# A change to a kernel

A Trainium2 kernel in raw Bass. Each change is traced through the code before it is run; then its result is given, and at the end why.

## The inputs

The reference program's inputs, by name, type and shape:

~~~text
L0_attn_x: float32 [32, 256, 128]
L0_attn_ln_w: float32 [128]
L0_attn_ln_b: float32 [128]
L0_attn_wq: float32 [16, 128, 8]
L0_attn_wk: float32 [16, 128, 8]
L0_attn_wv: float32 [16, 128, 8]
L0_attn_wo: float32 [128, 128]
L0_ffn_W: float32 [128, 128]
L0_ffn_b: float32 [128]
L0_ffn_lora_down: float32 [4, 100]
L0_ffn_lora_up: float32 [50, 4]
L0_ffn_down_aux: float32 [100, 128]
L0_ffn_up_aux: float32 [128, 50]
~~~

## The kernel

This version passes the check below. Parts that the changes do not touch are left out, as marked.

~~~python
from contextlib import ExitStack
import concourse.bass as bass
from concourse import mybir
F32 = mybir.dt.float32
BF16 = mybir.dt.bfloat16
ALU = mybir.AluOpType
ACT = mybir.ActivationFunctionType
P = 128
BATCHES, SEQ, D = 32, 256, 128
HEADS = 16
HD = D // HEADS
NB = SEQ // P
PARTS = 3
PART_ROWS = PARTS * HD
SPLIT_ROWS = PARTS * PART_ROWS
MAX_PARTS = 2
SCORE_ROWS = SPLIT_ROWS + MAX_PARTS
GROUP = 4
GROUPS = HEADS // GROUP
HALF = HEADS // 2
VW = P // GROUP
PW = SEQ + P
EPS = 1e-5
SCALE = float(HD) ** -0.5
LOWEST = -3.0e38
RING = 3
FIRST, LAST = -3, BATCHES + 2
LOOP_FROM = 4
LOOP_TO = LOOP_FROM + (BATCHES - 4 - LOOP_FROM) // RING * RING
RANK, DDIM, UDIM = 4, 100, 50
class Iteration:
    def __init__(self, eng, base, u, cache):
        self.eng, self.base, self.u, self.cache = eng, base, u, cache
        self.static = isinstance(base, int)
    def runs(self, offset):
        return not self.static or 0 <= self.base + self.u + offset < BATCHES
    def batch(self, offset):
        return self.base + (self.u + offset)
    def ring(self, offset):
        return ((self.base if self.static else LOOP_FROM) + self.u + offset) % RING
    def done(self, offset, per=1):
        c = self.u + offset + 1
        if self.static:
            return max(0, per * (self.base + c))
        if (c, per) not in self.cache:
            self.cache[c, per] = self.eng.snap((self.base + c) * per if per > 1 else self.base + c)
        return self.cache[c, per]
def iterate(eng, step):
    for it in range(FIRST, LOOP_FROM):
        step(Iteration(eng, it, 0, {}))
    with eng.Fori(LOOP_FROM, LOOP_TO - RING + 1, RING) as base:
        cache = {}
        for u in range(RING):
            step(Iteration(eng, base, u, cache))
    for it in range(LOOP_TO, LAST + 1):
        step(Iteration(eng, it, 0, {}))
def build(nc, x, ln_w, ln_b, wq, wk, wv, wo, w_t, bias, down_t, up_t, down_aux, up_aux_t, out):
    with ExitStack() as ctx:
        def sb(name, shape, dt=F32):
            return ctx.enter_context(nc.sbuf_tensor(name, shape, dt))
        def sem(name):
            return ctx.enter_context(nc.semaphore(name))
        def sems(name, n):
            return [sem(f"{name}{i}") for i in range(n)]
        max_bank = [ctx.enter_context(nc.psum_tensor(f"max_bank{i}", [P, 512], F32)) for i in range(2)]
        score_bank = [ctx.enter_context(nc.psum_tensor(f"score_bank{i}", [P, 512], F32)) for i in range(2)]
        pv_bank = [ctx.enter_context(nc.psum_tensor(f"pv_bank{i}", [P, 512], F32)) for i in range(2)]
        bank6 = ctx.enter_context(nc.psum_tensor("bank6", [P, 512], F32))
        bank7 = ctx.enter_context(nc.psum_tensor("bank7", [P, 512], F32))
        ident = sb("ident", [P, P])
# ... lines 71 to 73 left out
        wq_s, wk_s, wv_s, wo_s = (sb(n, [P, D]) for n in ("wq_s", "wk_s", "wv_s", "wo_s"))
        wf_s = sb("wf_s", [P, D])
# ... lines 76 to 83 left out
        xa = sb("xa", [P, NB, D])
        power = sb("power", [P, NB])
        st1, mv1, ve1, rs1 = sb("st1", [P, NB, 6]), sb("mv1", [P, NB, 2]), sb("ve1", [P, NB]), sb("rs1", [P, NB])
        xhat = sb("xhat", [P, NB, D])
        yT = sb("yT", [P, SEQ])
# ... lines 89 to 95 left out
        mT = [sb(f"mT{i}", [MAX_PARTS * HALF, SEQ], BF16) for i in range(2)]
        probs = sb("probs", [P, HEADS, 2 * SEQ])
        pv_s = [sb(f"pv_s{i}", [P, SEQ]) for i in range(2)]
        rden = sb("rden", [P, NB, GROUP])
        attn = sb("attn", [P, NB, D])
        attnT = sb("attnT", [P, SEQ])
        xr = sb("xr", [P, NB, D])
        z = sb("z", [P, NB, D])
        st2, mv2, ve2, rs2 = sb("st2", [P, NB, 6]), sb("mv2", [P, NB, 2]), sb("ve2", [P, NB]), sb("rs2", [P, NB])
        nm2 = sb("nm2", [P, NB])
        x1 = sb("x1", [P, NB, D])
        x1b = sb("x1b", [P, NB, D])
        x1T = sb("x1T", [P, SEQ])
        f = sb("f", [P, NB, D])
        st3, mv3, ve3, rs3 = sb("st3", [P, NB, 6]), sb("mv3", [P, NB, 2]), sb("ve3", [P, NB]), sb("rs3", [P, NB])
        y = sb("y", [P, NB, D])
        q_rows = nc.dram_tensor("q_rows", [(PART_ROWS + MAX_PARTS) * HEADS, SEQ], BF16).ap()
        k_rows = nc.dram_tensor("k_rows", [(2 * PARTS - 1) * P, SEQ], BF16).ap()
# ... lines 114 to 117 left out
        s_low = sem("low_rank_product")
        s_lowc = sem("low_rank_copied")
        s_xa, s_xr, s_st = sem("xa_loaded"), sem("xr_loaded"), sem("y_stored")
        s_ve1, s_ve2, s_ve3 = (sem(f"variance_plus_eps{i}") for i in (1, 2, 3))
        s_stat1, s_mv1, s_rs1, s_xhat = sem("stats1"), sem("mean_var1"), sem("rstd1"), sem("xhat_ready")
        s_xT, s_yT = sem("xT_in_bank6"), sem("yT_ready")
        s_qk, s_p1, s_rest, s_p2, s_p3 = (sem("qk_in_bank6"), sem("parts1_ready"), sem("rest_ready"),
# ... lines 125 to 127 left out
        s_v, s_vx = sem("v_in_bank6"), sem("v_ext_ready")
        s_mscore, s_mread = sems("max_scores_in_bank_h", HEADS), sems("row_max_of_h", HEADS)
        s_mp1, s_mp2 = sems("max_part1_", 2), sems("max_part2_", 2)
        s_mTp, s_mT = sems("maxT_in_bank", 2), sems("maxT_ready", 2)
        s_mrow = sems("max_rows_loaded", 2)
        s_score, s_exp = sems("scores_in_bank_h", HEADS), sems("exp_of_h", HEADS)
        s_mask = sems("probs_masked_group", GROUPS)
        s_pv, s_pvs = sems("pv_in_bank_group", GROUPS), sems("pv_copied_group", GROUPS)
        s_ot, s_rden, s_norm = sems("pvT_in_bank7_group", GROUPS), sems("rden_group", GROUPS), sems("attn_group", GROUPS)
        s_aT, s_aTs = sem("attnT_in_bank7"), sem("attnT_ready")
        s_wo, s_z = sem("out_in_bank7"), sem("z_ready")
        s_stat2, s_mv2, s_rs2, s_nm2, s_x1 = sem("stats2"), sem("mean_var2"), sem("rstd2"), sem("shift2"), sem("x1_ready")
        s_x1b, s_x1T, s_x1Ts = sem("x1_plus_bias"), sem("x1T_in_bank6"), sem("x1T_ready")
        s_ff, s_f = sem("linear_in_bank6"), sem("f_ready")
        s_stat3, s_mv3, s_rs3, s_y = sem("stats3"), sem("mean_var3"), sem("rstd3"), sem("y_ready")
        weights = [(wq_s, wq), (wk_s, wk), (wv_s, wv), (wo_s, wo), (w_raw, w_t), (lnw_s, ln_w), (lnb_s, ln_b),
                   (bias_row, bias), (down_s, down_t), (up_s, up_t), (daux_s, down_aux), (uaux_s, up_aux_t)]
        N_W = 16 * len(weights)
        N_CONST = 7
        EXPAND = 16 * 2 * PARTS
        STORES = 16 * 3
        MAX_ROWS = 16 * MAX_PARTS
        s_passed = {e: sem(f"waits_passed_{e}") for e in ("sp", "pool", "dve")}
        def alone(eng, name):
            eng.sem_inc(s_passed[name], 1)
        block = ctx.enter_context(nc.Block())
        def rows(dram, batch):
            return dram[bass.ds(batch, 1), :, :].rearrange("o (n p) d -> p (o n) d", p=P)
        @block.sync
        def _(sp):
# ... lines 158 to 182 left out
            def step(it):
                if it.runs(0):
                    max_rows(it, 1, 0)
                if it.runs(-3):
                    sp.wait_ge(s_y, it.done(-3))
                    sp.dma_start(rows(out, it.batch(-3)), y[:, :, :]).then_inc(s_st, 16)
                if it.runs(2):
                    sp.wait_ge(s_expand, it.done(1, EXPAND))
                    alone(sp, "sp")
                    sp.wait_ge(s_p3, it.done(2))
                    store_parts(it)
                    sp.wait_ge(s_score[HEADS - 1], it.done(-1))
                    alone(sp, "sp")
                    sp.wait_ge(s_stored, it.done(2, STORES))
                    expand(it)
                if it.runs(1):
                    max_rows(it, 0, 1)
                if it.runs(4):
                    sp.wait_ge(s_xhat, it.done(3))
                    sp.dma_start(xa[:, :, :], rows(x, it.batch(4))).then_inc(s_xa, 16)
                if it.runs(0):
                    sp.wait_ge(s_z, it.done(-1))
                    sp.dma_start(xr[:, :, :], rows(x, it.batch(0))).then_inc(s_xr, 16)
            iterate(sp, step)
            sp.wait_ge(s_st, 16 * BATCHES)
        @block.gpsimd
        def _(pool):
# ... lines 210 to 222 left out
            def split_max(it, half, offset):
                pool.wait_ge(s_mread[half * HALF + HALF - 1], it.done(offset))
                pool.wait_ge(s_mTp[half], it.done(offset - 1))
                alone(pool, "pool")
                pool.tensor_copy(mpart[half][:, :, 0, :], rowmax[half][:, :, :]).then_inc(s_mp1[half], 1)
                pool.wait_ge(s_mp1[half], it.done(offset))
                pool.tensor_tensor(mpart[half][:, :, 1, :], rowmax[half][:, :, :], mpart[half][:, :, 0, :],
                                   ALU.subtract).then_inc(s_mp2[half], 1)
            def mask(it, group, offset):
                for h in range(GROUP * group, GROUP * group + GROUP):
                    pool.wait_ge(s_exp[h], it.done(offset))
                alone(pool, "pool")
                t = probs[:, GROUP * group:GROUP * group + GROUP, :].rearrange("p h (c s) -> p (h c) s", s=SEQ)[:, :, 0:P]
                pool.affine_select(out=t, in_=t, compare_op=ALU.is_ge, fill=0.0, base=0,
                                   pattern=[[0, GROUP * NB], [1, P]], channel_multiplier=-1)\
                    .then_inc(s_mask[group], 1)
            def rstd(it, ve, rs, added, signal, offset):
                pool.wait_ge(added, it.done(offset))
                pool.tensor_tensor(rs[:, :], ve[:, :], power[:, :], ALU.pow).then_inc(signal, 1)
            def normalise(it, source, stats, scale, target, ready, offset):
                for n in range(NB):
                    ins = pool.tensor_scalar(target[:, n, :], source[:, n, :], stats[:, n, 0:1], scale[:, n:n + 1],
                                             ALU.subtract, ALU.mult)
                ins.then_inc(ready, 1)
            def step(it):
                if it.runs(0):
                    split_max(it, 1, 0)
                if it.runs(-1):
                    mask(it, GROUPS - 1, -1)
                if it.runs(-2):
                    rstd(it, ve2, rs2, s_ve2, s_rs2, -2)
                if it.runs(-3):
                    rstd(it, ve3, rs3, s_ve3, s_rs3, -3)
                    pool.wait_ge(s_rs3, it.done(-3))
                    pool.wait_ge(s_st, it.done(-4, 16))
                    alone(pool, "pool")
                    normalise(it, f, mv3, rs3, y, s_y, -3)
                if it.runs(0):
                    mask(it, 0, 0)
                if it.runs(2):
                    pool.wait_ge(s_p2, it.done(2))
                    pool.tensor_tensor(parts[:, 2, :, :], rest[:, :, :], parts[:, 1, :, :],
                                       ALU.subtract).then_inc(s_p3, 1)
                if it.runs(-2):
                    pool.wait_ge(s_x1, it.done(-2))
                    pool.wait_ge(s_f, it.done(-3))
                    pool.tensor_tensor(x1b[:, :, :], x1[:, :, :],
                                       bias_s[:, :].rearrange("p (o d) -> p o d", o=1).to_broadcast([P, NB, D]),
                                       ALU.add).then_inc(s_x1b, 1)
                if it.runs(1):
                    split_max(it, 0, 1)
                if it.runs(0):
                    mask(it, 1, 0)
                if it.runs(3):
                    rstd(it, ve1, rs1, s_ve1, s_rs1, 3)
                    pool.wait_ge(s_rs1, it.done(3))
                    pool.wait_ge(s_xT, it.done(2))
                    alone(pool, "pool")
                    normalise(it, xa, mv1, rs1, xhat, s_xhat, 3)
                if it.runs(0):
                    mask(it, 2, 0)
            iterate(pool, step)
        @block.scalar
        def _(act):
            def bank6_and_7(it, h):
# ... lines 288 to 291 left out
                        .then_inc(s_yT, 1)
                if h == 1 and it.runs(-1):
                    copy_pv(it, 2, -1)
                if h == 6 and it.runs(-2):
                    act.wait_ge(s_rs2, it.done(-2))
                    act.wait_ge(s_nm2, it.done(-2))
                    act.wait_ge(s_x1T, it.done(-3))
                    act.wait_ge(s_x1b, it.done(-3))
                    for n in range(NB):
                        ins = act.activation(x1[:, n, :], z[:, n, :], ACT.Identity, bias=nm2[:, n:n + 1],
                                             scale=rs2[:, n:n + 1])
                    ins.then_inc(s_x1, 1)
                if h == 3 and it.runs(2):
                    act.wait_ge(s_qk, it.done(2))
                    act.wait_ge(s_stored, it.done(1, STORES))
                    act.activation(parts[:, 0, :, :], bank6[:, :].rearrange("p (a s) -> p a s", a=2), ACT.Copy)\
                        .then_inc(s_p1, 1)
                if h == 4 and it.runs(0):
                    copy_maxT(it, 1, 0, bank7)
                if h == 5 and it.runs(-1):
                    copy_pv(it, 3, -1)
                if h == 5 and it.runs(2):
                    act.wait_ge(s_rest, it.done(2))
                    act.activation(parts[:, 1, :, :], rest[:, :, :], ACT.Copy).then_inc(s_p2, 1)
                if h == 6 and it.runs(2):
                    act.wait_ge(s_v, it.done(2))
                    act.wait_ge(s_pv[GROUPS - 1], it.done(-1))
                    act.wait_ge(s_const2, 2)
                    act.activation(v_ext[it.ring(2)][:, :, :, 0:HD],
                                   bank6[:, 0:SEQ].rearrange("p (n h e) -> p n h e", n=NB, h=HEADS), ACT.Copy)\
                        .then_inc(s_vx, 1)
                if h == 9 and it.runs(-2):
                    act.wait_ge(s_x1T, it.done(-2))
                    act.wait_ge(s_ff, it.done(-3))
                    act.activation(x1T[:, :], bank6[:, 0:SEQ], ACT.Copy).then_inc(s_x1Ts, 1)
                if h == 9 and it.runs(0):
                    copy_pv(it, 0, 0)
                if h == 10 and it.runs(-1):
                    act.wait_ge(s_aT, it.done(-1))
                    act.wait_ge(s_wo, it.done(-2))
                    act.activation(attnT[:, :], bank7[:, 0:SEQ], ACT.Copy).then_inc(s_aTs, 1)
                if h == 12 and it.runs(1):
                    copy_maxT(it, 0, 1, bank6)
                if h == 13 and it.runs(0):
                    copy_pv(it, 1, 0)
            def copy_pv(it, group, offset):
                act.wait_ge(s_pv[group], it.done(offset))
                act.wait_ge(s_ot[(group + 2) % GROUPS], it.done(offset if group >= 2 else offset - 1))
                act.activation(pv_s[group % 2][:, :], pv_bank[group % 2][:, 0:SEQ], ACT.Copy)\
                    .then_inc(s_pvs[group], 1)
            def copy_maxT(it, half, offset, bank):
                act.wait_ge(s_mTp[half], it.done(offset))
                act.wait_ge(s_mrow[half], it.done(offset - 1, MAX_ROWS))
                act.activation(mT[half][:, :], bank[:, :].bitcast(BF16)[0:MAX_PARTS * HALF, 0:SEQ], ACT.Copy)\
                    .then_inc(s_mT[half], 1)
            def step(it):
                for h in range(HEADS):
                    if it.runs(0):
                        act.wait_ge(s_score[h], it.done(0))
                        act.wait_ge(s_pv[h // GROUP], it.done(-1))
                        act.activation(probs[:, h, 0:PW], score_bank[h % 2][:, 0:PW], ACT.Exp, scale=SCALE)\
                            .then_inc(s_exp[h], 1)
                    bank6_and_7(it, h)
# ... lines 355 to 357 left out
        def _(dve):
# ... lines 359 to 377 left out
            def stats(source, st, signal):
                for n in range(NB):
                    ins = dve.bn_stats(st[:, n, :], source[:, n, :])
                ins.then_inc(signal, 1)
            def aggregate(st, mv, signal):
                for n in range(NB):
                    ins = dve.bn_aggr(mv[:, n, :], st[:, n, :])
                ins.then_inc(signal, 1)
            def add_eps(mv, ve, signal):
                dve.tensor_scalar(ve[:, :], mv[:, :, 1:2].rearrange("p n o -> p (n o)"), EPS, None, ALU.add)\
                    .then_inc(signal, 1)
            def pvT():
                return bank7[:, 0:SEQ].rearrange("p (n g w) -> p n g w", n=NB, g=GROUP)
            def reciprocal(it, group, offset):
                dve.wait_ge(s_ot[group], it.done(offset))
                dve.reciprocal(rden[:, :, :], pvT()[:, :, :, HD]).then_inc(s_rden[group], 1)
            def divide(it, group, offset):
                dve.wait_ge(s_rden[group], it.done(offset))
                if group == 0:
                    dve.wait_ge(s_aT, it.done(offset - 1))
                o = attn[:, :, group * GROUP * HD:(group + 1) * GROUP * HD].rearrange("p n (g e) -> p n g e", g=GROUP)
                dve.tensor_tensor(o, pvT()[:, :, :, 0:HD],
                                  rden[:, :, :].rearrange("p n (g o) -> p n g o", o=1).to_broadcast([P, NB, GROUP, HD]),
                                  ALU.mult).then_inc(s_norm[group], 1)
            NORMS = {6: (2, -1), 8: (3, -1), 12: (0, 0), 0: (1, -1)}
            def side(it, h):
                if h == 0 and it.runs(-2):
                    dve.wait_ge(s_stat2, it.done(-2))
                    alone(dve, "dve")
                    aggregate(st2, mv2, s_mv2)
                if h == 1 and it.runs(-3):
                    dve.wait_ge(s_mv3, it.done(-3))
                    add_eps(mv3, ve3, s_ve3)
                if h == 1 and it.runs(-2):
                    dve.wait_ge(s_mv2, it.done(-2))
                    add_eps(mv2, ve2, s_ve2)
                if h == 4 and it.runs(-2):
                    dve.wait_ge(s_rs2, it.done(-2))
                    dve.scalar_tensor_tensor(out=nm2[:, :], in0=mv2[:, :, 0:1].rearrange("p n o -> p (n o)"), scalar=-1.0,
                                             in1=rs2[:, :], op0=ALU.mult, op1=ALU.mult).then_inc(s_nm2, 1)
                if h == 4 and it.runs(2):
                    dve.wait_ge(s_p1, it.done(2))
                    dve.wait_ge(s_p3, it.done(1))
                    dve.tensor_tensor(rest[:, :, :], bank6[:, :].rearrange("p (a s) -> p a s", a=2),
                                      parts[:, 0, :, :], ALU.subtract).then_inc(s_rest, 1)
                if h == 8 and it.runs(3):
                    dve.wait_ge(s_xa, it.done(3, 16))
                    stats(xa, st1, s_stat1)
                if h == 9 and it.runs(3):
                    dve.wait_ge(s_stat1, it.done(3))
                    alone(dve, "dve")
                    aggregate(st1, mv1, s_mv1)
                if h == 10 and it.runs(3):
                    dve.wait_ge(s_mv1, it.done(3))
                    add_eps(mv1, ve1, s_ve1)
                if h == 14 and it.runs(-2):
                    dve.wait_ge(s_ff, it.done(-2))
                    dve.wait_ge(s_x1b, it.done(-2))
                    dve.wait_ge(s_y, it.done(-3))
                    dve.tensor_tensor(f[:, :, :], bank6[:, 0:SEQ].rearrange("p (n d) -> p n d", n=NB), x1b[:, :, :],
                                      ALU.add).then_inc(s_f, 1)
                if h == 15 and it.runs(-2):
                    dve.wait_ge(s_f, it.done(-2))
                    stats(f, st3, s_stat3)
                if h == 14 and it.runs(-1):
                    dve.wait_ge(s_wo, it.done(-1))
                    dve.wait_ge(s_xr, it.done(-1, 16))
                    dve.wait_ge(s_x1, it.done(-2))
                    dve.scalar_tensor_tensor(out=z[:, :, :], in0=xr[:, :, :], scalar=2.0,
                                             in1=bank7[:, 0:SEQ].rearrange("p (n d) -> p n d", n=NB),
                                             op0=ALU.mult, op1=ALU.add).then_inc(s_z, 1)
                if h == 0 and it.runs(-3):
                    dve.wait_ge(s_stat3, it.done(-3))
                    alone(dve, "dve")
                    aggregate(st3, mv3, s_mv3)
                if h == 15 and it.runs(-1):
                    dve.wait_ge(s_z, it.done(-1))
                    stats(z, st2, s_stat2)
            def step(it):
                for h in range(HEADS):
                    group, offset = NORMS.get(h, (None, 0))
                    if group is not None and it.runs(offset):
                        reciprocal(it, group, offset)
                    if it.runs(1):
                        half, c = h // HALF, h % HALF
                        dve.wait_ge(s_mscore[h], it.done(1))
                        if c == 0:
                            dve.wait_ge(s_mp2[half], it.done(0))
                        alone(dve, "dve")
                        for n, (a, b) in enumerate(((0, P), (P, PW))):
                            ins = dve.tensor_tensor_reduce(max_bank[h % 2][:, a:b], max_bank[h % 2][:, a:b],
                                                           causal[:, SEQ - (b - a):SEQ], 1.0, LOWEST, ALU.add, ALU.max,
                                                           rowmax[half][:, n, c:c + 1])
                        ins.then_inc(s_mread[h], 1)
                    if group is not None and it.runs(offset):
                        divide(it, group, offset)
                    side(it, h)
            iterate(dve, step)
        @block.tensor
        def _(pe):
# ... lines 478 to 506 left out
            def pv(it, group, offset, n):
                r = it.ring(offset)
                if n == 0:
                    pe.wait_ge(s_mask[group], it.done(offset))
                    pe.wait_ge(s_pvs[(group + 2) % GROUPS], it.done(offset if group >= 2 else offset - 1))
                    if group == 0:
                        pe.wait_ge(s_vx, it.done(offset))
                for g in range(GROUP):
# ... lines 515 to 518 left out
                                    start=(n == 0), stop=(n == NB - 1), skip_group_check=True)
                if n == NB - 1:
                    ins.then_inc(s_pv[group], 1)
            def transpose2(bank, source, signal):
                for n in range(NB):
                    ins = pe.transpose(bank[:, n * P:n * P + P], source(n), ident[:, :])
                ins.then_inc(signal, 1)
            def pv_transpose(it, group, offset):
                pe.wait_ge(s_pvs[group], it.done(offset))
                transpose2(bank7, lambda n: pv_s[group % 2][:, n * P:n * P + P], s_ot[group])
            def max_transpose(it, half, offset, bank):
                pe.wait_ge(s_mp2[half], it.done(offset))
                for n in range(NB):
                    ins = pe.transpose(bank[:, :].bitcast(BF16)[0:MAX_PARTS * HALF, n * P:n * P + P],
                                       mpart[half][:, n, :, :].rearrange("p a h -> p (a h)"), ident_b[:, :])
                ins.then_inc(s_mTp[half], 1)
            def in_bank6(it, h):
                if h == 0 and it.runs(2):
                    pe.wait_ge(s_f, it.done(-3))
                    pe.wait_ge(s_mT[0], it.done(0))
                    pe.wait_ge(s_vx, it.done(1))
                    pe.wait_ge(s_xhat, it.done(2))
                    transpose2(bank6, lambda n: xhat[:, n, :], s_xT)
                if h == 2 and it.runs(2):
                    pe.wait_ge(s_yT, it.done(2))
                    pe.matmul(bank6[:, 0:SEQ], wq_s[:, :], yT[:, :], start=True, stop=True)
                    pe.matmul(bank6[:, SEQ:2 * SEQ], wk_s[:, :], yT[:, :], start=True, stop=True).then_inc(s_qk, 1)
                if h == 5 and it.runs(2):
                    pe.wait_ge(s_rest, it.done(2))
                    for n in range(NB):
                        ins = pe.matmul(bank6[:, n * D:n * D + D], yT[:, n * P:n * P + P], wv_s[:, :],
                                        start=True, stop=True)
                    ins.then_inc(s_v, 1)
                if h == 8 and it.runs(-2):
                    if it.runs(2):
                        pe.wait_ge(s_vx, it.done(2))
                    else:
                        pe.wait_ge(s_mT[0], min(it.done(0), BATCHES))
                        pe.wait_ge(s_vx, BATCHES)
                        pe.wait_ge(s_f, it.done(-3))
                    pe.wait_ge(s_x1, it.done(-2))
                    transpose2(bank6, lambda n: x1[:, n, :], s_x1T)
                if h == 11 and it.runs(1):
                    pe.wait_ge(s_vx, it.done(2) if it.runs(2) else BATCHES)
                    pe.wait_ge(s_x1Ts, it.done(-2))
                    max_transpose(it, 0, 1, bank6)
                if h == 13 and it.runs(-2):
                    pe.wait_ge(s_mT[0], it.done(1) if it.runs(1) else BATCHES)
                    pe.wait_ge(s_x1Ts, it.done(-2))
                    for n in range(NB):
                        ins = pe.matmul(bank6[:, n * D:n * D + D], x1T[:, n * P:n * P + P], wf_s[:, :],
                                        start=True, stop=True)
                    ins.then_inc(s_ff, 1)
            def in_bank7(it, h):
                if h == 3 and it.runs(0):
                    pe.wait_ge(s_norm[1], it.done(-1))
                    max_transpose(it, 1, 0, bank7)
                if h == 5 and it.runs(-1):
                    pe.wait_ge(s_norm[1], it.done(-1))
                    pe.wait_ge(s_mT[1], it.done(0) if it.runs(0) else BATCHES)
                    pv_transpose(it, 2, -1)
                if h == 7 and it.runs(-1):
                    pe.wait_ge(s_norm[2], it.done(-1))
                    pv_transpose(it, 3, -1)
                if h == 9 and it.runs(-1):
                    pe.wait_ge(s_norm[3], it.done(-1))
                    transpose2(bank7, lambda n: attn[:, n, :], s_aT)
                if h == 11 and it.runs(0):
                    pe.wait_ge(s_mT[1], it.done(0))
                    pe.wait_ge(s_aTs, it.done(-1))
                    pv_transpose(it, 0, 0)
                if h == 13 and it.runs(-1):
                    pe.wait_ge(s_norm[0], it.done(0) if it.runs(0) else BATCHES)
                    pe.wait_ge(s_aTs, it.done(-1))
                    for n in range(NB):
                        ins = pe.matmul(bank7[:, n * D:n * D + D], attnT[:, n * P:n * P + P], wo_s[:, :],
                                        start=True, stop=True)
                    ins.then_inc(s_wo, 1)
                if h == 15 and it.runs(0):
                    pe.wait_ge(s_norm[0], it.done(0))
                    pe.wait_ge(s_z, it.done(-1))
                    pv_transpose(it, 1, 0)
            PVS = {3: (3, -1, 0), 4: (3, -1, 1), 7: (0, 0, 0), 8: (0, 0, 1), 11: (1, 0, 0), 12: (1, 0, 1),
                   15: (2, 0, 0), 0: (2, -1, 1)}
            def step(it):
                for h in range(HEADS):
                    if it.runs(1):
                        max_scores(it, h)
                    if it.runs(0):
                        scores(it, h)
                    if h in PVS:
                        group, offset, n = PVS[h]
                        if it.runs(offset):
                            pv(it, group, offset, n)
                    in_bank6(it, h)
                    in_bank7(it, h)
            iterate(pe, step)
def kernel(**inputs):
# ... lines 617 to 640 left out
    args = [nc.dram_tensor(k, a.shape, mybir.dt.from_np(a.dtype), kind="ExternalInput").ap() for k, a in arrays.items()]
    out = nc.dram_tensor("out", (BATCHES, SEQ, D), F32, kind="ExternalOutput").ap()
# ... lines 643 to 646 left out
~~~

## The check

Each version is built for the chip and then run in the instruction-level simulator with its race detector on. The run must end, and the outputs must be finite and agree with the reference within bounds. A version can fail by a data race, a semaphore race, a deadlock, NaN or inf, wrong values, a read of memory that it has not written, or a refusal by the build. The simulator fills memory that was never written with NaN and refuses most reads of bytes that still belong to an earlier tile.

## Change 1, to the kernel above

~~~diff
--- before.py
+++ after.py
@@ -41,7 +41,7 @@
     def done(self, offset, per=1):
         c = self.u + offset + 1
         if self.static:
-            return max(0, per * (self.base + c))
+            return per * min(max(0, self.base + c), BATCHES)
         if (c, per) not in self.cache:
             self.cache[c, per] = self.eng.snap((self.base + c) * per if per > 1 else self.base + c)
         return self.cache[c, per]
@@ -96,13 +96,13 @@
         mT = [sb(f"mT{i}", [MAX_PARTS * HALF, SEQ], BF16) for i in range(2)]
         probs = sb("probs", [P, HEADS, 2 * SEQ])
         pv_s = [sb(f"pv_s{i}", [P, SEQ]) for i in range(2)]
-        rden = sb("rden", [P, NB, GROUP])
+        rden = [sb(f"rden{i}", [P, NB, GROUP]) for i in range(2)]
         attn = sb("attn", [P, NB, D])
         attnT = sb("attnT", [P, SEQ])
         xr = sb("xr", [P, NB, D])
         z = sb("z", [P, NB, D])
         st2, mv2, ve2, rs2 = sb("st2", [P, NB, 6]), sb("mv2", [P, NB, 2]), sb("ve2", [P, NB]), sb("rs2", [P, NB])
-        nm2 = sb("nm2", [P, NB])
+        nm2, nm3 = sb("nm2", [P, NB]), sb("nm3", [P, NB])
         x1 = sb("x1", [P, NB, D])
         x1b = sb("x1b", [P, NB, D])
         x1T = sb("x1T", [P, SEQ])
@@ -118,6 +118,7 @@
         s_low = sem("low_rank_product")
         s_lowc = sem("low_rank_copied")
         s_xa, s_xr, s_st = sem("xa_loaded"), sem("xr_loaded"), sem("y_stored")
+        s_nm3 = sem("shift3")
         s_ve1, s_ve2, s_ve3 = (sem(f"variance_plus_eps{i}") for i in (1, 2, 3))
         s_stat1, s_mv1, s_rs1, s_xhat = sem("stats1"), sem("mean_var1"), sem("rstd1"), sem("xhat_ready")
         s_xT, s_yT = sem("xT_in_bank6"), sem("yT_ready")
@@ -133,7 +134,7 @@
         s_score, s_exp = sems("scores_in_bank_h", HEADS), sems("exp_of_h", HEADS)
         s_mask = sems("probs_masked_group", GROUPS)
         s_pv, s_pvs = sems("pv_in_bank_group", GROUPS), sems("pv_copied_group", GROUPS)
-        s_ot, s_rden, s_norm = sems("pvT_in_bank7_group", GROUPS), sems("rden_group", GROUPS), sems("attn_group", GROUPS)
+        s_ot, s_rden, s_norm = sems("pvT_in_bank_group", GROUPS), sems("rden_group", GROUPS), sems("attn_group", GROUPS)
         s_aT, s_aTs = sem("attnT_in_bank7"), sem("attnT_ready")
         s_wo, s_z = sem("out_in_bank7"), sem("z_ready")
         s_stat2, s_mv2, s_rs2, s_nm2, s_x1 = sem("stats2"), sem("mean_var2"), sem("rstd2"), sem("shift2"), sem("x1_ready")
@@ -183,9 +184,6 @@
             def step(it):
                 if it.runs(0):
                     max_rows(it, 1, 0)
-                if it.runs(-3):
-                    sp.wait_ge(s_y, it.done(-3))
-                    sp.dma_start(rows(out, it.batch(-3)), y[:, :, :]).then_inc(s_st, 16)
                 if it.runs(2):
                     sp.wait_ge(s_expand, it.done(1, EXPAND))
                     alone(sp, "sp")
@@ -203,6 +201,9 @@
                 if it.runs(0):
                     sp.wait_ge(s_z, it.done(-1))
                     sp.dma_start(xr[:, :, :], rows(x, it.batch(0))).then_inc(s_xr, 16)
+                if it.runs(-3):
+                    sp.wait_ge(s_y, it.done(-3))
+                    sp.dma_start(rows(out, it.batch(-3)), y[:, :, :]).then_inc(s_st, 16)
             iterate(sp, step)
             sp.wait_ge(s_st, 16 * BATCHES)
         @block.gpsimd
@@ -239,11 +240,6 @@
             def rstd(it, ve, rs, added, signal, offset):
                 pool.wait_ge(added, it.done(offset))
                 pool.tensor_tensor(rs[:, :], ve[:, :], power[:, :], ALU.pow).then_inc(signal, 1)
-            def normalise(it, source, stats, scale, target, ready, offset):
-                for n in range(NB):
-                    ins = pool.tensor_scalar(target[:, n, :], source[:, n, :], stats[:, n, 0:1], scale[:, n:n + 1],
-                                             ALU.subtract, ALU.mult)
-                ins.then_inc(ready, 1)
             def step(it):
                 if it.runs(0):
                     split_max(it, 1, 0)
@@ -251,36 +247,36 @@
                     mask(it, GROUPS - 1, -1)
                 if it.runs(-2):
                     rstd(it, ve2, rs2, s_ve2, s_rs2, -2)
-                if it.runs(-3):
-                    rstd(it, ve3, rs3, s_ve3, s_rs3, -3)
-                    pool.wait_ge(s_rs3, it.done(-3))
-                    pool.wait_ge(s_st, it.done(-4, 16))
-                    alone(pool, "pool")
-                    normalise(it, f, mv3, rs3, y, s_y, -3)
                 if it.runs(0):
                     mask(it, 0, 0)
                 if it.runs(2):
                     pool.wait_ge(s_p2, it.done(2))
                     pool.tensor_tensor(parts[:, 2, :, :], rest[:, :, :], parts[:, 1, :, :],
                                        ALU.subtract).then_inc(s_p3, 1)
+                if it.runs(1):
+                    split_max(it, 0, 1)
+                if it.runs(0):
+                    mask(it, 1, 0)
+                if it.runs(-3):
+                    rstd(it, ve3, rs3, s_ve3, s_rs3, -3)
+                if it.runs(3):
+                    rstd(it, ve1, rs1, s_ve1, s_rs1, 3)
                 if it.runs(-2):
                     pool.wait_ge(s_x1, it.done(-2))
                     pool.wait_ge(s_f, it.done(-3))
                     pool.tensor_tensor(x1b[:, :, :], x1[:, :, :],
                                        bias_s[:, :].rearrange("p (o d) -> p o d", o=1).to_broadcast([P, NB, D]),
                                        ALU.add).then_inc(s_x1b, 1)
-                if it.runs(1):
-                    split_max(it, 0, 1)
                 if it.runs(0):
-                    mask(it, 1, 0)
+                    mask(it, 2, 0)
                 if it.runs(3):
-                    rstd(it, ve1, rs1, s_ve1, s_rs1, 3)
                     pool.wait_ge(s_rs1, it.done(3))
                     pool.wait_ge(s_xT, it.done(2))
                     alone(pool, "pool")
-                    normalise(it, xa, mv1, rs1, xhat, s_xhat, 3)
-                if it.runs(0):
-                    mask(it, 2, 0)
+                    for n in range(NB):
+                        ins = pool.tensor_scalar(xhat[:, n, :], xa[:, n, :], mv1[:, n, 0:1], rs1[:, n:n + 1],
+                                                 ALU.subtract, ALU.mult)
+                    ins.then_inc(s_xhat, 1)
             iterate(pool, step)
         @block.scalar
         def _(act):
@@ -292,8 +288,7 @@
                         .then_inc(s_yT, 1)
                 if h == 1 and it.runs(-1):
                     copy_pv(it, 2, -1)
-                if h == 6 and it.runs(-2):
-                    act.wait_ge(s_rs2, it.done(-2))
+                if h == 7 and it.runs(-2):
                     act.wait_ge(s_nm2, it.done(-2))
                     act.wait_ge(s_x1T, it.done(-3))
                     act.wait_ge(s_x1b, it.done(-3))
@@ -301,39 +296,46 @@
                         ins = act.activation(x1[:, n, :], z[:, n, :], ACT.Identity, bias=nm2[:, n:n + 1],
                                              scale=rs2[:, n:n + 1])
                     ins.then_inc(s_x1, 1)
-                if h == 3 and it.runs(2):
+                if h == 4 and it.runs(2):
                     act.wait_ge(s_qk, it.done(2))
                     act.wait_ge(s_stored, it.done(1, STORES))
                     act.activation(parts[:, 0, :, :], bank6[:, :].rearrange("p (a s) -> p a s", a=2), ACT.Copy)\
                         .then_inc(s_p1, 1)
-                if h == 4 and it.runs(0):
+                if h == 3 and it.runs(0):
                     copy_maxT(it, 1, 0, bank7)
                 if h == 5 and it.runs(-1):
                     copy_pv(it, 3, -1)
-                if h == 5 and it.runs(2):
+                if h == 6 and it.runs(2):
                     act.wait_ge(s_rest, it.done(2))
                     act.activation(parts[:, 1, :, :], rest[:, :, :], ACT.Copy).then_inc(s_p2, 1)
-                if h == 6 and it.runs(2):
+                if h == 8 and it.runs(2):
                     act.wait_ge(s_v, it.done(2))
                     act.wait_ge(s_pv[GROUPS - 1], it.done(-1))
                     act.wait_ge(s_const2, 2)
                     act.activation(v_ext[it.ring(2)][:, :, :, 0:HD],
                                    bank6[:, 0:SEQ].rearrange("p (n h e) -> p n h e", n=NB, h=HEADS), ACT.Copy)\
                         .then_inc(s_vx, 1)
-                if h == 9 and it.runs(-2):
+                if h == 14 and it.runs(-2):
                     act.wait_ge(s_x1T, it.done(-2))
                     act.wait_ge(s_ff, it.done(-3))
                     act.activation(x1T[:, :], bank6[:, 0:SEQ], ACT.Copy).then_inc(s_x1Ts, 1)
                 if h == 9 and it.runs(0):
                     copy_pv(it, 0, 0)
-                if h == 10 and it.runs(-1):
+                if h == 12 and it.runs(-1):
                     act.wait_ge(s_aT, it.done(-1))
                     act.wait_ge(s_wo, it.done(-2))
                     act.activation(attnT[:, :], bank7[:, 0:SEQ], ACT.Copy).then_inc(s_aTs, 1)
-                if h == 12 and it.runs(1):
+                if h == 11 and it.runs(1):
                     copy_maxT(it, 0, 1, bank6)
                 if h == 13 and it.runs(0):
                     copy_pv(it, 1, 0)
+                if h == 15 and it.runs(-3):
+                    act.wait_ge(s_nm3, it.done(-3))
+                    act.wait_ge(s_st, it.done(-4, 16))
+                    for n in range(NB):
+                        ins = act.activation(y[:, n, :], f[:, n, :], ACT.Identity, bias=nm3[:, n:n + 1],
+                                             scale=rs3[:, n:n + 1])
+                    ins.then_inc(s_y, 1)
             def copy_pv(it, group, offset):
                 act.wait_ge(s_pv[group], it.done(offset))
                 act.wait_ge(s_ot[(group + 2) % GROUPS], it.done(offset if group >= 2 else offset - 1))
@@ -386,40 +388,68 @@
             def add_eps(mv, ve, signal):
                 dve.tensor_scalar(ve[:, :], mv[:, :, 1:2].rearrange("p n o -> p (n o)"), EPS, None, ALU.add)\
                     .then_inc(signal, 1)
-            def pvT():
-                return bank7[:, 0:SEQ].rearrange("p (n g w) -> p n g w", n=NB, g=GROUP)
+            def pvT(group):
+                return pv_bank[group % 2][:, SEQ:2 * SEQ].rearrange("p (n g w) -> p n g w", n=NB, g=GROUP)
             def reciprocal(it, group, offset):
                 dve.wait_ge(s_ot[group], it.done(offset))
-                dve.reciprocal(rden[:, :, :], pvT()[:, :, :, HD]).then_inc(s_rden[group], 1)
+                dve.reciprocal(rden[group % 2][:, :, :], pvT(group)[:, :, :, HD]).then_inc(s_rden[group], 1)
             def divide(it, group, offset):
                 dve.wait_ge(s_rden[group], it.done(offset))
                 if group == 0:
                     dve.wait_ge(s_aT, it.done(offset - 1))
                 o = attn[:, :, group * GROUP * HD:(group + 1) * GROUP * HD].rearrange("p n (g e) -> p n g e", g=GROUP)
-                dve.tensor_tensor(o, pvT()[:, :, :, 0:HD],
-                                  rden[:, :, :].rearrange("p n (g o) -> p n g o", o=1).to_broadcast([P, NB, GROUP, HD]),
+                dve.tensor_tensor(o, pvT(group)[:, :, :, 0:HD],
+                                  rden[group % 2][:, :, :].rearrange("p n (g o) -> p n g o", o=1).to_broadcast([P, NB, GROUP, HD]),
                                   ALU.mult).then_inc(s_norm[group], 1)
-            NORMS = {6: (2, -1), 8: (3, -1), 12: (0, 0), 0: (1, -1)}
+            NORMS = {4: (2, -1), 8: (3, -1), 12: (0, 0), 0: (1, -1)}
+            def shift(mv, rs, nm, signal):
+                dve.scalar_tensor_tensor(out=nm[:, :], in0=mv[:, :, 0:1].rearrange("p n o -> p (n o)"), scalar=-1.0,
+                                         in1=rs[:, :], op0=ALU.mult, op1=ALU.mult).then_inc(signal, 1)
             def side(it, h):
+                if h == 15 and it.runs(-1):
+                    dve.wait_ge(s_wo, it.done(-1))
+                    dve.wait_ge(s_xr, it.done(-1, 16))
+                    dve.wait_ge(s_x1, it.done(-2))
+                    dve.scalar_tensor_tensor(out=z[:, :, :], in0=xr[:, :, :], scalar=2.0,
+                                             in1=bank7[:, 0:SEQ].rearrange("p (n d) -> p n d", n=NB),
+                                             op0=ALU.mult, op1=ALU.add).then_inc(s_z, 1)
                 if h == 0 and it.runs(-2):
+                    dve.wait_ge(s_z, it.done(-2))
+                    stats(z, st2, s_stat2)
+                if h == 1 and it.runs(-2):
                     dve.wait_ge(s_stat2, it.done(-2))
                     alone(dve, "dve")
                     aggregate(st2, mv2, s_mv2)
-                if h == 1 and it.runs(-3):
-                    dve.wait_ge(s_mv3, it.done(-3))
-                    add_eps(mv3, ve3, s_ve3)
-                if h == 1 and it.runs(-2):
+                if h == 2 and it.runs(-2):
                     dve.wait_ge(s_mv2, it.done(-2))
                     add_eps(mv2, ve2, s_ve2)
-                if h == 4 and it.runs(-2):
+                if h == 5 and it.runs(-2):
                     dve.wait_ge(s_rs2, it.done(-2))
-                    dve.scalar_tensor_tensor(out=nm2[:, :], in0=mv2[:, :, 0:1].rearrange("p n o -> p (n o)"), scalar=-1.0,
-                                             in1=rs2[:, :], op0=ALU.mult, op1=ALU.mult).then_inc(s_nm2, 1)
-                if h == 4 and it.runs(2):
+                    shift(mv2, rs2, nm2, s_nm2)
+                if h == 5 and it.runs(2):
                     dve.wait_ge(s_p1, it.done(2))
                     dve.wait_ge(s_p3, it.done(1))
                     dve.tensor_tensor(rest[:, :, :], bank6[:, :].rearrange("p (a s) -> p a s", a=2),
                                       parts[:, 0, :, :], ALU.subtract).then_inc(s_rest, 1)
+                if h == 7 and it.runs(-3):
+                    dve.wait_ge(s_ff, it.done(-3))
+                    dve.wait_ge(s_x1b, it.done(-3))
+                    dve.wait_ge(s_y, it.done(-4))
+                    dve.tensor_tensor(f[:, :, :], bank7[:, 0:SEQ].rearrange("p (n d) -> p n d", n=NB), x1b[:, :, :],
+                                      ALU.add).then_inc(s_f, 1)
+                if h == 9 and it.runs(-3):
+                    dve.wait_ge(s_f, it.done(-3))
+                    stats(f, st3, s_stat3)
+                if h == 10 and it.runs(-3):
+                    dve.wait_ge(s_stat3, it.done(-3))
+                    alone(dve, "dve")
+                    aggregate(st3, mv3, s_mv3)
+                if h == 11 and it.runs(-3):
+                    dve.wait_ge(s_mv3, it.done(-3))
+                    add_eps(mv3, ve3, s_ve3)
+                if h == 14 and it.runs(-3):
+                    dve.wait_ge(s_rs3, it.done(-3))
+                    shift(mv3, rs3, nm3, s_nm3)
                 if h == 8 and it.runs(3):
                     dve.wait_ge(s_xa, it.done(3, 16))
                     stats(xa, st1, s_stat1)
@@ -430,29 +460,6 @@
                 if h == 10 and it.runs(3):
                     dve.wait_ge(s_mv1, it.done(3))
                     add_eps(mv1, ve1, s_ve1)
-                if h == 14 and it.runs(-2):
-                    dve.wait_ge(s_ff, it.done(-2))
-                    dve.wait_ge(s_x1b, it.done(-2))
-                    dve.wait_ge(s_y, it.done(-3))
-                    dve.tensor_tensor(f[:, :, :], bank6[:, 0:SEQ].rearrange("p (n d) -> p n d", n=NB), x1b[:, :, :],
-                                      ALU.add).then_inc(s_f, 1)
-                if h == 15 and it.runs(-2):
-                    dve.wait_ge(s_f, it.done(-2))
-                    stats(f, st3, s_stat3)
-                if h == 14 and it.runs(-1):
-                    dve.wait_ge(s_wo, it.done(-1))
-                    dve.wait_ge(s_xr, it.done(-1, 16))
-                    dve.wait_ge(s_x1, it.done(-2))
-                    dve.scalar_tensor_tensor(out=z[:, :, :], in0=xr[:, :, :], scalar=2.0,
-                                             in1=bank7[:, 0:SEQ].rearrange("p (n d) -> p n d", n=NB),
-                                             op0=ALU.mult, op1=ALU.add).then_inc(s_z, 1)
-                if h == 0 and it.runs(-3):
-                    dve.wait_ge(s_stat3, it.done(-3))
-                    alone(dve, "dve")
-                    aggregate(st3, mv3, s_mv3)
-                if h == 15 and it.runs(-1):
-                    dve.wait_ge(s_z, it.done(-1))
-                    stats(z, st2, s_stat2)
             def step(it):
                 for h in range(HEADS):
                     group, offset = NORMS.get(h, (None, 0))
@@ -508,7 +515,7 @@
                 r = it.ring(offset)
                 if n == 0:
                     pe.wait_ge(s_mask[group], it.done(offset))
-                    pe.wait_ge(s_pvs[(group + 2) % GROUPS], it.done(offset if group >= 2 else offset - 1))
+                    pe.wait_ge(s_norm[(group + 2) % GROUPS], it.done(offset if group >= 2 else offset - 1))
                     if group == 0:
                         pe.wait_ge(s_vx, it.done(offset))
                 for g in range(GROUP):
@@ -519,87 +526,69 @@
                                     start=(n == 0), stop=(n == NB - 1), skip_group_check=True)
                 if n == NB - 1:
                     ins.then_inc(s_pv[group], 1)
-            def transpose2(bank, source, signal):
+            def transpose2(bank, source, signal, at=0):
                 for n in range(NB):
-                    ins = pe.transpose(bank[:, n * P:n * P + P], source(n), ident[:, :])
+                    ins = pe.transpose(bank[:, at + n * P:at + n * P + P], source(n), ident[:, :])
                 ins.then_inc(signal, 1)
             def pv_transpose(it, group, offset):
                 pe.wait_ge(s_pvs[group], it.done(offset))
-                transpose2(bank7, lambda n: pv_s[group % 2][:, n * P:n * P + P], s_ot[group])
+                transpose2(pv_bank[group % 2], lambda n: pv_s[group % 2][:, n * P:n * P + P], s_ot[group], at=SEQ)
             def max_transpose(it, half, offset, bank):
                 pe.wait_ge(s_mp2[half], it.done(offset))
                 for n in range(NB):
                     ins = pe.transpose(bank[:, :].bitcast(BF16)[0:MAX_PARTS * HALF, n * P:n * P + P],
                                        mpart[half][:, n, :, :].rearrange("p a h -> p (a h)"), ident_b[:, :])
                 ins.then_inc(s_mTp[half], 1)
+            def linear(bank, source, weight, signal):
+                for n in range(NB):
+                    ins = pe.matmul(bank[:, n * D:n * D + D], source[:, n * P:n * P + P], weight[:, :],
+                                    start=True, stop=True)
+                ins.then_inc(signal, 1)
             def in_bank6(it, h):
                 if h == 0 and it.runs(2):
-                    pe.wait_ge(s_f, it.done(-3))
+                    pe.wait_ge(s_vx, it.done(1))
                     pe.wait_ge(s_mT[0], it.done(0))
-                    pe.wait_ge(s_vx, it.done(1))
+                    pe.wait_ge(s_x1Ts, it.done(-3))
                     pe.wait_ge(s_xhat, it.done(2))
                     transpose2(bank6, lambda n: xhat[:, n, :], s_xT)
-                if h == 2 and it.runs(2):
+                if h == 3 and it.runs(2):
                     pe.wait_ge(s_yT, it.done(2))
                     pe.matmul(bank6[:, 0:SEQ], wq_s[:, :], yT[:, :], start=True, stop=True)
                     pe.matmul(bank6[:, SEQ:2 * SEQ], wk_s[:, :], yT[:, :], start=True, stop=True).then_inc(s_qk, 1)
-                if h == 5 and it.runs(2):
+                if h == 7 and it.runs(2):
                     pe.wait_ge(s_rest, it.done(2))
-                    for n in range(NB):
-                        ins = pe.matmul(bank6[:, n * D:n * D + D], yT[:, n * P:n * P + P], wv_s[:, :],
-                                        start=True, stop=True)
-                    ins.then_inc(s_v, 1)
-                if h == 8 and it.runs(-2):
-                    if it.runs(2):
-                        pe.wait_ge(s_vx, it.done(2))
-                    else:
-                        pe.wait_ge(s_mT[0], min(it.done(0), BATCHES))
-                        pe.wait_ge(s_vx, BATCHES)
-                        pe.wait_ge(s_f, it.done(-3))
-                    pe.wait_ge(s_x1, it.done(-2))
-                    transpose2(bank6, lambda n: x1[:, n, :], s_x1T)
-                if h == 11 and it.runs(1):
-                    pe.wait_ge(s_vx, it.done(2) if it.runs(2) else BATCHES)
-                    pe.wait_ge(s_x1Ts, it.done(-2))
+                    linear(bank6, yT, wv_s, s_v)
+                if h == 10 and it.runs(1):
+                    pe.wait_ge(s_vx, it.done(2))
+                    pe.wait_ge(s_x1Ts, it.done(-3))
                     max_transpose(it, 0, 1, bank6)
                 if h == 13 and it.runs(-2):
-                    pe.wait_ge(s_mT[0], it.done(1) if it.runs(1) else BATCHES)
-                    pe.wait_ge(s_x1Ts, it.done(-2))
-                    for n in range(NB):
-                        ins = pe.matmul(bank6[:, n * D:n * D + D], x1T[:, n * P:n * P + P], wf_s[:, :],
-                                        start=True, stop=True)
-                    ins.then_inc(s_ff, 1)
+                    pe.wait_ge(s_vx, it.done(2))
+                    pe.wait_ge(s_mT[0], it.done(1))
+                    pe.wait_ge(s_x1, it.done(-2))
+                    pe.wait_ge(s_x1Ts, it.done(-3))
+                    transpose2(bank6, lambda n: x1[:, n, :], s_x1T)
             def in_bank7(it, h):
-                if h == 3 and it.runs(0):
-                    pe.wait_ge(s_norm[1], it.done(-1))
+                if h == 2 and it.runs(0):
+                    pe.wait_ge(s_z, it.done(-2))
                     max_transpose(it, 1, 0, bank7)
-                if h == 5 and it.runs(-1):
-                    pe.wait_ge(s_norm[1], it.done(-1))
-                    pe.wait_ge(s_mT[1], it.done(0) if it.runs(0) else BATCHES)
-                    pv_transpose(it, 2, -1)
-                if h == 7 and it.runs(-1):
-                    pe.wait_ge(s_norm[2], it.done(-1))
-                    pv_transpose(it, 3, -1)
-                if h == 9 and it.runs(-1):
+                if h == 5 and it.runs(-3):
+                    pe.wait_ge(s_mT[1], it.done(0))
+                    pe.wait_ge(s_z, it.done(-2))
+                    pe.wait_ge(s_x1Ts, it.done(-3))
+                    linear(bank7, x1T, wf_s, s_ff)
+                if h == 10 and it.runs(-1):
+                    pe.wait_ge(s_mT[1], it.done(0))
+                    pe.wait_ge(s_z, it.done(-2))
+                    pe.wait_ge(s_f, it.done(-3))
                     pe.wait_ge(s_norm[3], it.done(-1))
                     transpose2(bank7, lambda n: attn[:, n, :], s_aT)
-                if h == 11 and it.runs(0):
-                    pe.wait_ge(s_mT[1], it.done(0))
+                if h == 13 and it.runs(-1):
                     pe.wait_ge(s_aTs, it.done(-1))
-                    pv_transpose(it, 0, 0)
-                if h == 13 and it.runs(-1):
-                    pe.wait_ge(s_norm[0], it.done(0) if it.runs(0) else BATCHES)
-                    pe.wait_ge(s_aTs, it.done(-1))
-                    for n in range(NB):
-                        ins = pe.matmul(bank7[:, n * D:n * D + D], attnT[:, n * P:n * P + P], wo_s[:, :],
-                                        start=True, stop=True)
-                    ins.then_inc(s_wo, 1)
-                if h == 15 and it.runs(0):
-                    pe.wait_ge(s_norm[0], it.done(0))
-                    pe.wait_ge(s_z, it.done(-1))
-                    pv_transpose(it, 1, 0)
+                    linear(bank7, attnT, wo_s, s_wo)
             PVS = {3: (3, -1, 0), 4: (3, -1, 1), 7: (0, 0, 0), 8: (0, 0, 1), 11: (1, 0, 0), 12: (1, 0, 1),
                    15: (2, 0, 0), 0: (2, -1, 1)}
+            PVTS = {7: (3, -1), 11: (0, 0), 15: (1, 0), 3: (2, -1)}
             def step(it):
                 for h in range(HEADS):
                     if it.runs(1):
@@ -610,6 +599,10 @@
                         group, offset, n = PVS[h]
                         if it.runs(offset):
                             pv(it, group, offset, n)
+                    if h in PVTS:
+                        group, offset = PVTS[h]
+                        if it.runs(offset):
+                            pv_transpose(it, group, offset)
                     in_bank6(it, h)
                     in_bank7(it, h)
             iterate(pe, step)
~~~

### Trace

1. Hunks in order.
   - `done`: static values are clamped to 0..BATCHES before the multiplication by `per`.
   - `rden` becomes two buffers, and `nm3` and `s_nm3` are new.
   - The SP store of `y` moves to the end of the step.
   - Pool: `normalise` goes, so Pool no longer writes `y`. `rstd` 3, `rstd` 1 and the `x1b` add are reordered, and `xhat` is written inline.
   - ACT: several copies move to other h, the wait on `s_rs2` goes, and `y` is written at h=15.
   - DVE: `pvT` reads `pv_bank[group % 2][:, SEQ:2 * SEQ]`. The LayerNorm pieces move, and `f` is read from bank7 at offset -3.
   - PE: `pv` waits on `s_norm`, pv transposes go to the pv banks, `linear` is a helper, and the bank6/bank7 order is rewritten.

2. `done`. The loop has LOOP_TO = 4 + 24//3*3 = 28, so looped iterations are 4..27. The largest looped value is 27+3+1 = 31 and needs no clamp. At it=34, `it.done(0)` gives 32, the final count of `s_mT[1]`, so the tail waits can be met. At it=1, `done(-3)` is 0. Closed.

3. pv banks, size and bits. A bank is 512 fp32; pv uses 0:256 and the transposes 256:512. Could a transpose clear the written-bits between the n=0 and n=1 matmuls of a pv group? `PVS` opens group 3 at h=3..4 (bank 1) while `PVTS` puts group 2 at h=3 (bank 0). Group 0 at 7..8 is bank 0 against group 3 in bank 1. Group 1 at 11..12 is bank 1 against group 0. Group 2 at 15..0 is bank 0 against group 1. The Trainium skill's PSUM page limits the clear to the bank addressed, so no open group loses bits.

4. pv banks, collisions between engines. That page also says two engines on one bank and quadrant collide even on different columns.
   - ACT copies group g after `s_pv[g]`. PE transposes into that bank only after `pe.wait_ge(s_pvs[group], ...)`.
   - DVE reads after `s_ot[g]`.
   - The next writer is pv of group g+2, which waits on `s_norm[(group + 2) % GROUPS]`: the offset itself for groups 2 and 3, the batch before for 0 and 1. Example: pv(2) of batch 10 waits for norm[0] = 11.

   Each pair is ordered.

5. `rden[group % 2]`. Does a reciprocal overwrite values a divide still reads? Reciprocal of g waits on `s_ot[g]`, after pv(g), after norm of group g-2, which used the same buffer. `pv_s` is likewise protected by `s_ot[(group + 2) % GROUPS]` in `copy_pv`.

6. `attn` read at PE h=10, now behind `s_norm[3]`. At it=32 pv(0,0) does not run, so PE has no separate wait for norm[2]. Divide 2 (h=4) precedes divide 3 (h=8) on DVE, whose queue the Trainium skill's TensorE page describes as strict FIFO, and the VectorE page starts the next operation after the pipe empties. The increment of divide 3 therefore covers divide 2 for another engine. `divide` of group 0 waits on `s_aT` of the previous batch.

7. bank6. The order is xT (h=0), qk (3), v (7), maxT (10), x1T (13). Readers: yT copy, parts (ACT h=4), rest (DVE h=5), `v_ext` (ACT 8), `copy_maxT` (11), x1T copy (14).
   - h=0 waits `s_vx`, `s_mT[0]`, `s_x1Ts` at done(-3): the copy of batch it-3 made at it-1, the last reader.
   - h=7 waits `s_rest`, itself after `s_p1`.
   - h=10 waits `s_vx` done(2); h=13 waits `s_mT[0]` done(1).

   `f` no longer reads bank6, so dropping `s_f` here loses nothing.

8. bank7. The order is maxT (h=2), linear for f (5), aT (10), wo (13).
   - h=2 waits `s_z` done(-2), the reader at h=15 of the step before.
   - h=5 waits `s_mT[1]`.
   - h=10 waits `s_f` done(-3), the h=7 read.
   - h=13 waits `s_aTs`.

   At it=34 only h=5 runs, with counts 32. Closed.

9. LayerNorm 2. ACT drops `s_rs2` but waits `s_nm2`, raised by an instruction behind DVE's `s_rs2` wait, so `rs2` is covered. `nm2` and `rs2` are rewritten only after z of that batch, which waited `s_x1` for the one before. Stats of z at h=0 wait on `s_z`; the next `z` waits on `s_x1`, later than those stats through nm2.

10. LayerNorm 3. First trip it=3: ff(0) at PE h=5, f(0) at h=7, stats 9, aggregate 10, eps 11, Pool `rstd`, shift 14, ACT `y` at 15, SP store. `rs3` reaches ACT through `s_nm3`. `f` of the next batch waits `s_y` done(-4), which protects `f`, `rs3`, `nm3`, `mv3` downstream. `y` is rewritten after `s_st` done(-4,16), the previous store. `nm3` is written in full by `shift` before its first read. The `y` activation has the same operand form as the `x1` one.

11. x1 and x1b. `x1` waits `s_x1T` and `s_x1b` of the previous batch; `x1b` waits `s_f` done(-3), now DVE h=7 of the same step. `f` reads the older `x1b`, made by Pool one step earlier. The ACT write of `x1T` waits `s_ff` done(-3). No overwrite is open.

12. Deadlock, middle trip. PE h=7 needs mask 0, norm[2] and rest. Mask 0 needs exp of h≤3 and `rstd` 2 (ve2, DVE h=2). Norm[2] needs PE h=3. Rest (DVE h=5) needs parts (ACT 4) and qk (PE 3), besides nm2 via Pool's `rstd` 2. All lie earlier.
    - Pool's mask 1 needs p2 (ACT 6), mread[7] and exp[7]; pv(1) wants it at h=11.
    - `rstd` 3 then needs DVE h=11, which needs no pv(1). `x1b` needs ACT h=7 and DVE h=7.
    - Mask 2, behind these, is wanted by PE h=15; DVE h=14 wants rs3, which needs DVE 11 and mask 1 ahead of it on Pool.
    - DVE h=15 wants wo (PE 13), which needs ACT 12, which needs PE 10, which needs DVE 8.

    SP waits `s_z` and `s_y` last; its next `max_rows` follows. `max_rows`, `scores`, `max_scores`, `expand` and `store_parts` are left out and unchanged, so exact cross waits there cannot be traced. What SP delays (half 1 maxima) comes from ACT h=3 of the next step, so the move adds no printed cycle.

13. Pool's moves. `rs1` is rewritten after ve1(3), which follows `s_xa`, loaded after `s_xhat`; the earlier reader is finished. `xhat` keeps its `s_rs1` and `s_xT` waits and `alone`.

14. Forecast: no fault stands. The riskiest new access is DVE's read of the upper half of a pv bank beside PE's next pv in that bank; `pe.wait_ge(s_norm[(group + 2) % GROUPS], ...)` closes it. Remaining doubt lies in unprinted waits. A pass is expected.

Verdict before the run: it passes the check (chance of passing: 85 in 100).

### Result

The version failed with a data race.

~~~text
PsumBankConflict: PSUM bank conflict (core 0): PE WRITE(bank7) and the earlier DVE READ(bank7) both use PSUM bank 7, partitions 0-31, and nothing orders them: the earlier instruction is DVE instruction #2946 and engine PE is only synchronized with DVE instructions through #2945.
Prior Instruction I-3528 : DVE TensorTensor wait:S[y_ready]>=30 out=[dt.float32@f_set:[[256, 128], [1, 256]]] in=[dt.float32@bank7_set:[[512, 128], [1, 256]], dt.float32@x1b_set:[[256, 128], [1, 256]]] op=AluOpType.add  update:S[f_ready]++1
Current Instruction I-5722 :  PE Matmult wait:S[x1T_ready]>=32 out=[dt.float32@bank7_set:[[512, 128], [1, 128]]] in=[dt.float32@wf_s_set:[[128, 128], [1, 128]], dt.float32@x1T_set:[[256, 128], [1, 128]]] start_tensor_calc=True stop_tensor_calc=True tile_size=(128, 128) tile_position=(0, 0) 
~~~

## Trying a fix

The PE line waits for `x1T_ready` >= 32, so it is the bank7 `linear` at h=5 of it=34, batch 31. The earlier DVE line waits for `y_ready` >= 30, its `done(-4)` at it=33: the add that forms `f` of batch 30 from bank7. PE normally learns of that read through `s_f` `done(-3)` in the h=10 block, but that block asks for `runs(-1)`, so its last trip is it=32, with count 30. At it=34 the h=5 waits cover `s_mT[1]`, `s_z` and `s_x1Ts`, none raised by that add. The change set this off by putting the linear into bank7 with those waits only. A repair can make the drain's linear wait for the previous batch's `s_f`. Guarding h=5 directly serves it=34; printed bank6 and pv-bank tails keep their reader waits.

~~~diff
--- before.py
+++ after.py
@@ -574,4 +574,6 @@
                     max_transpose(it, 1, 0, bank7)
                 if h == 5 and it.runs(-3):
+                    if not it.runs(-1):
+                        pe.wait_ge(s_f, it.done(-4))
                     pe.wait_ge(s_mT[1], it.done(0))
                     pe.wait_ge(s_z, it.done(-2))
~~~

The new wait runs only at it=33 and it=34, for counts 30 and 31. Count 31 is raised by the very add in the message, so PE passes it before writing bank7. Count 32 needs this linear's `s_ff`, hence follows the wait, and no cycle arises. Loop trips are static-free of it and keep the h=10 wait. What remains is a second fault in the last trip, or in unprinted lines; a pass is likely. Chance of passing: 90 in 100.

The patched version passed the check.

The run confirms that with the added wait the check finds no race and no second fault; the patched version was not run on a chip. The patch cures the fault: at it=34 PE waits for the read it would overwrite. At it=33 the wait for 30 adds no order, since h=10 of it=32 asked for that count already. In the last trip it gives up only the overlap of `linear` with that add, and all of the change stays.

## Why change 1 failed

The rule is the code's own semaphores plus the Trainium skill's PSUM page: two engines must not use one bank and quadrant unordered. Before the change `f` was read from bank6. PE's next write there waited on `s_f` at h=0 while `it.runs(2)` held, and in the `else` branch at h=8 in the tail.

The page says the hardware does not arbitrate: an overlap raises `PSUM_COLLISION`, and a late read could get batch 31's product. The chip is exposed too; whether the timing overlaps there was not run.

The trace in hindsight. Step 8 went wrong. It closed bank7 with "h=10 waits `s_f` done(-3), the h=7 read" and "At it=34 only h=5 runs, with counts 32. Closed." It checked that the counts could be reached, not whether they order the h=7 read of it=33. Evaluating the two guards at it=33 and it=34 would have shown the gap. Step 14's "no fault stands" rests on that closure and is false with it.

Step 7 is true of bank6, which `f` no longer reads; what was missed is that the same protection was owed on bank7 in the tail.

Step 6 let divide 3's increment cover divide 2 at it=32 by queue order. The VectorE page says an instruction that is not held starts before the pipe empties, and that the DRAIN is no visibility fence. So the reason that step 6 gives is too broad. Its conclusion is not shown false: the reciprocal of group 3 stands between the two divides, and divide 3 waits for it through `s_rden[3]`. The patched version keeps this order; the checker accepts it, and it was not run on a chip.

To carry over. When a result moves to another PSUM bank or other reused buffer in a software pipeline, run the drain iterations with every `runs` guard. A wait inside a block for a younger batch vanishes there while a later writer of the same memory may still run, and that writer then needs the order from another wait.
